# Decay-table semaphores, the sync queue's tail order and the placement of the early score masking on the vector engine

A Trainium2 kernel in raw Bass, reviewed for correctness before it was run.

## The reference

~~~python
import numpy as np
import jax
import jax.numpy as jnp
def _softmax(x, axis=-1):
    return jax.nn.softmax(x, axis=axis)
def _gelu(x):
    return jax.nn.gelu(x, approximate=True)
def _silu(x):
    return jax.nn.silu(x)
def _sigmoid(x):
    return jax.nn.sigmoid(x)
def _layernorm(x, axis=-1, eps=1e-05):
    m = jnp.mean(x, axis=axis, keepdims=True)
    v = jnp.var(x, axis=axis, keepdims=True)
    return (x - m) / jnp.sqrt(v + eps)
def _scatter_add(tgt, idx, src, axis=0):
    return tgt.at[idx].add(src)
def _segment_sum(src, seg, n):
    return jax.ops.segment_sum(src, seg, n)
kernel_name = 'mk_seq_postln_d1_jaxref_r8_9eb48a'
def setup_inputs(seed: int=0):
    np.random.seed(seed)
    _w = jnp.asarray
    def _L0_attn_setup():
        import jax, jax.numpy as jnp
        import numpy as np
        H = 32
        D = 64
        BS = 32
        LAYER_IDX = 0
        NUM_LAYERS = 32
        EPS = 1e-05
        def _decay_buffers():
            base = 1.0 / 2.0 ** (8.0 / H)
            rate = base ** (jnp.arange(H, dtype=jnp.float32) + 1.0)
            factor = 1.0 - LAYER_IDX / (NUM_LAYERS - 1 + 1e-05) + 1e-05
            slope = (rate * factor)[:, None, None]
            r = jnp.arange(BS, dtype=jnp.float32) + 1.0
            query_decay = jnp.exp(-slope * r[:, None])
            key_decay = jnp.exp(-slope * (BS - r[:, None]))
            dd = r[:, None] - r[None, :]
            dd = slope * dd[None, :, :]
            dd = jnp.where(dd >= 0, -dd, -jnp.inf)
            diagonal_decay = jnp.exp(dd)[None]
            block_decay = jnp.exp(-slope * BS)
            return (slope, query_decay, key_decay, diagonal_decay, block_decay)
        def _rmsnorm(x, w):
            v = jnp.mean(x.astype(jnp.float32) ** 2, axis=-1, keepdims=True)
            return (x * jax.lax.rsqrt(v + EPS)).astype(x.dtype) * w
        key = jax.random.key(seed)
        ks = jax.random.split(key, 4)
        b, s, hid = (2, 512, 256)
        return {'hidden_states': jax.random.normal(ks[0], (b, s, hid), jnp.float32), 'qkv_w': jax.random.normal(ks[1], (3 * H * D, hid), jnp.float32) * 0.02, 'out_w': jax.random.normal(ks[2], (hid, H * D), jnp.float32) * 0.02, 'gate_w': jax.random.normal(ks[3], (H * D, hid), jnp.float32) * 0.02, 'norm_w': jnp.ones((H * D,), jnp.float32)}
    _L0_attn_in = _L0_attn_setup()
    def _L0_ffn_setup():
        import jax, jax.numpy as jnp
        import numpy as np
        E, K, H, F = (64, 6, 256, 96)
        G, KG = (8, 4)
        SHARED_F = 96
        SCALE = 2.5
        T = 2 * 128
        CAP = 2 * (T * K // E)
        def _grouped_topk(logits, bias):
            scores = jax.nn.sigmoid(logits.astype(jnp.float32))
            scores_b = scores + bias[None, :]
            gs = scores_b.reshape(-1, G, E // G)
            group_scores = jnp.sum(jax.lax.top_k(gs, 2)[0], axis=-1)
            gidx = jax.lax.top_k(group_scores, KG)[1]
            rows = jnp.arange(group_scores.shape[0])[:, None]
            group_mask = jnp.zeros_like(group_scores).at[rows, gidx].set(1.0)
            score_mask = jnp.repeat(group_mask, E // G, axis=-1) > 0
            tmp = jnp.where(score_mask, scores_b, -jnp.inf)
            topk_ids = jax.lax.top_k(tmp, K)[1]
            topk_w = jnp.take_along_axis(scores, topk_ids, axis=-1)
            topk_w = topk_w / jnp.sum(topk_w, axis=-1, keepdims=True)
            return (topk_w * SCALE, topk_ids)
        def _routed_moe(x, topk_w, topk_ids, w_gate, w_up, w_down):
            Tn = x.shape[0]
            flat_e = topk_ids.reshape(-1)
            order = jnp.argsort(flat_e)
            se = flat_e[order]
            pos = jnp.arange(Tn * K) - jnp.searchsorted(se, se, side='left')
            tok = order // K
            valid = pos < CAP
            slot = jnp.where(valid, pos, CAP)
            buf = jnp.zeros((E, CAP + 1, H), x.dtype).at[se, slot].set(x[tok])[:, :CAP]
            h = jax.nn.silu(jnp.einsum('ech,ehf->ecf', buf, w_gate)) * jnp.einsum('ech,ehf->ecf', buf, w_up)
            out = jnp.einsum('ecf,efh->ech', h, w_down)
            gathered = out[se, jnp.minimum(pos, CAP - 1)] * valid.astype(x.dtype)[:, None]
            w = topk_w.reshape(-1)[order].astype(x.dtype)[:, None]
            return jax.ops.segment_sum(gathered * w, tok, num_segments=Tn)
        key = jax.random.key(seed)
        ks = jax.random.split(key, 9)
        s = 0.02
        return dict(hidden_states=jax.random.normal(ks[0], (2, 128, H), jnp.float32), gate_w=jax.random.normal(ks[1], (H, E), jnp.float32) * s, bias=jax.random.normal(ks[2], (E,), jnp.float32) * s, w_gate=jax.random.normal(ks[3], (E, H, F), jnp.float32) * s, w_up=jax.random.normal(ks[4], (E, H, F), jnp.float32) * s, w_down=jax.random.normal(ks[5], (E, F, H), jnp.float32) * s, ws_gate=jax.random.normal(ks[6], (H, SHARED_F), jnp.float32) * s, ws_up=jax.random.normal(ks[7], (H, SHARED_F), jnp.float32) * s, ws_down=jax.random.normal(ks[8], (SHARED_F, H), jnp.float32) * s)
    _L0_ffn_in = _L0_ffn_setup()
    _d = {'L0_attn_hidden_states': _L0_attn_in['hidden_states'], 'L0_attn_qkv_w': _L0_attn_in['qkv_w'], 'L0_attn_out_w': _L0_attn_in['out_w'], 'L0_attn_gate_w': _L0_attn_in['gate_w'], 'L0_attn_norm_w': _L0_attn_in['norm_w'], 'L0_ffn_gate_w': _L0_ffn_in['gate_w'], 'L0_ffn_bias': _L0_ffn_in['bias'], 'L0_ffn_w_gate': _L0_ffn_in['w_gate'], 'L0_ffn_w_up': _L0_ffn_in['w_up'], 'L0_ffn_w_down': _L0_ffn_in['w_down'], 'L0_ffn_ws_gate': _L0_ffn_in['ws_gate'], 'L0_ffn_ws_up': _L0_ffn_in['ws_up'], 'L0_ffn_ws_down': _L0_ffn_in['ws_down']}
    _x0 = _d['L0_attn_hidden_states']
    _d['L0_attn_hidden_states'] = jax.random.normal(jax.random.fold_in(jax.random.key(seed), 1), (16, 256, 256), dtype=_x0.dtype)
    del _x0
    return _d
def reference(L0_attn_hidden_states, L0_attn_qkv_w, L0_attn_out_w, L0_attn_gate_w, L0_attn_norm_w, L0_ffn_gate_w, L0_ffn_bias, L0_ffn_w_gate, L0_ffn_w_up, L0_ffn_w_down, L0_ffn_ws_gate, L0_ffn_ws_up, L0_ffn_ws_down):
    def _L0_attn_ref(hidden_states, qkv_w, out_w, gate_w, norm_w):
        import jax, jax.numpy as jnp
        import numpy as np
        H = 32
        D = 64
        BS = 32
        LAYER_IDX = 0
        NUM_LAYERS = 32
        EPS = 1e-05
        def _decay_buffers():
            base = 1.0 / 2.0 ** (8.0 / H)
            rate = base ** (jnp.arange(H, dtype=jnp.float32) + 1.0)
            factor = 1.0 - LAYER_IDX / (NUM_LAYERS - 1 + 1e-05) + 1e-05
            slope = (rate * factor)[:, None, None]
            r = jnp.arange(BS, dtype=jnp.float32) + 1.0
            query_decay = jnp.exp(-slope * r[:, None])
            key_decay = jnp.exp(-slope * (BS - r[:, None]))
            dd = r[:, None] - r[None, :]
            dd = slope * dd[None, :, :]
            dd = jnp.where(dd >= 0, -dd, -jnp.inf)
            diagonal_decay = jnp.exp(dd)[None]
            block_decay = jnp.exp(-slope * BS)
            return (slope, query_decay, key_decay, diagonal_decay, block_decay)
        def _rmsnorm(x, w):
            v = jnp.mean(x.astype(jnp.float32) ** 2, axis=-1, keepdims=True)
            return (x * jax.lax.rsqrt(v + EPS)).astype(x.dtype) * w
        b, s, hid = hidden_states.shape
        nb = s // BS
        _, qd, kd, dd, bd = _decay_buffers()
        qkv = jax.nn.silu(hidden_states @ qkv_w.T)
        qkv = qkv.reshape(b, s, H, 3 * D)
        q, k, v = jnp.split(qkv, 3, axis=-1)
        def to_blocks(t):
            return t.transpose(0, 2, 1, 3).reshape(b, H, nb, BS, D).transpose(2, 0, 1, 3, 4)
        qb, kb, vb = (to_blocks(q), to_blocks(k), to_blocks(v))
        qd_ = qd[None]
        kd_ = kd[None]
        bd_ = bd[None]
        def step(state, blk):
            qi, ki, vi = blk
            aw = jnp.einsum('bhid,bhjd->bhij', qi, ki) * dd
            intra = jnp.einsum('bhij,bhjd->bhid', aw, vi)
            inter = jnp.einsum('bhid,bhde->bhie', qi * qd_, state)
            new_state = state * bd_ + jnp.einsum('bhsd,bhse->bhde', ki * kd_, vi)
            return (new_state, intra + inter)
        state0 = jnp.zeros((b, H, D, D), hidden_states.dtype)
        _, ys = jax.lax.scan(step, state0, (qb, kb, vb))
        attn = ys.transpose(1, 2, 0, 3, 4).reshape(b, H, s, D)
        attn = attn.transpose(0, 2, 1, 3).reshape(b, s, H * D)
        attn = _rmsnorm(attn, norm_w)
        gate = jax.nn.sigmoid(hidden_states @ gate_w.T)
        return gate * attn @ out_w.T
    def _L0_ffn_ref(hidden_states, gate_w, bias, w_gate, w_up, w_down, ws_gate, ws_up, ws_down):
        import jax, jax.numpy as jnp
        import numpy as np
        E, K, H, F = (64, 6, 256, 96)
        G, KG = (8, 4)
        SHARED_F = 96
        SCALE = 2.5
        T = 2 * 128
        CAP = 2 * (T * K // E)
        def _grouped_topk(logits, bias):
            scores = jax.nn.sigmoid(logits.astype(jnp.float32))
            scores_b = scores + bias[None, :]
            gs = scores_b.reshape(-1, G, E // G)
            group_scores = jnp.sum(jax.lax.top_k(gs, 2)[0], axis=-1)
            gidx = jax.lax.top_k(group_scores, KG)[1]
            rows = jnp.arange(group_scores.shape[0])[:, None]
            group_mask = jnp.zeros_like(group_scores).at[rows, gidx].set(1.0)
            score_mask = jnp.repeat(group_mask, E // G, axis=-1) > 0
            tmp = jnp.where(score_mask, scores_b, -jnp.inf)
            topk_ids = jax.lax.top_k(tmp, K)[1]
            topk_w = jnp.take_along_axis(scores, topk_ids, axis=-1)
            topk_w = topk_w / jnp.sum(topk_w, axis=-1, keepdims=True)
            return (topk_w * SCALE, topk_ids)
        def _routed_moe(x, topk_w, topk_ids, w_gate, w_up, w_down):
            Tn = x.shape[0]
            flat_e = topk_ids.reshape(-1)
            order = jnp.argsort(flat_e)
            se = flat_e[order]
            pos = jnp.arange(Tn * K) - jnp.searchsorted(se, se, side='left')
            tok = order // K
            valid = pos < CAP
            slot = jnp.where(valid, pos, CAP)
            buf = jnp.zeros((E, CAP + 1, H), x.dtype).at[se, slot].set(x[tok])[:, :CAP]
            h = jax.nn.silu(jnp.einsum('ech,ehf->ecf', buf, w_gate)) * jnp.einsum('ech,ehf->ecf', buf, w_up)
            out = jnp.einsum('ecf,efh->ech', h, w_down)
            gathered = out[se, jnp.minimum(pos, CAP - 1)] * valid.astype(x.dtype)[:, None]
            w = topk_w.reshape(-1)[order].astype(x.dtype)[:, None]
            return jax.ops.segment_sum(gathered * w, tok, num_segments=Tn)
        orig_shape = hidden_states.shape
        x = hidden_states.reshape(-1, H)
        router_logits = x @ gate_w
        topk_w, topk_ids = _grouped_topk(router_logits, bias)
        y = _routed_moe(x, topk_w, topk_ids, w_gate, w_up, w_down)
        shared = jax.nn.silu(x @ ws_gate) * (x @ ws_up) @ ws_down
        return (y + shared).reshape(orig_shape)
    x = L0_attn_hidden_states
    x = _layernorm(x + _L0_attn_ref(x, L0_attn_qkv_w, L0_attn_out_w, L0_attn_gate_w, L0_attn_norm_w), axis=-1)
    x = _layernorm(x + _L0_ffn_ref(x, L0_ffn_gate_w, L0_ffn_bias, L0_ffn_w_gate, L0_ffn_w_up, L0_ffn_w_down, L0_ffn_ws_gate, L0_ffn_ws_up, L0_ffn_ws_down), axis=-1)
    return x
_drawn_inputs = setup_inputs
def setup_inputs(seed=0):
    import zlib
    import numpy as np
    out = dict(_drawn_inputs(seed))
    spreads = {'L0_attn_norm_w': (1.0, 0.2)}
    factors = {'L0_ffn_gate_w': 8.0,
     'L0_ffn_bias': 8.0,
     'L0_ffn_w_gate': 8.0,
     'L0_ffn_w_up': 8.0,
     'L0_ffn_w_down': 8.0,
     'L0_ffn_ws_gate': 5.553,
     'L0_ffn_ws_up': 5.493,
     'L0_ffn_ws_down': 5.476}
    for name, (base, spread) in spreads.items():
        noise = np.random.default_rng([zlib.crc32(name.encode()), seed]).standard_normal(out[name].shape)
        drawn = base * np.exp(spread * noise) if base else spread * noise
        out[name] = jnp.asarray(drawn.astype(out[name].dtype))
    for name, factor in factors.items():
        out[name] = (out[name] * factor).astype(out[name].dtype)
    return out
~~~

## The kernel before

This version passed the check below.

Parts that the change does not touch are left out, as marked.

~~~python
import concourse.bass as bass
from concourse import mybir
from contextlib import ExitStack
F32 = mybir.dt.float32
F16 = mybir.dt.float16
U32 = mybir.dt.uint32
ALU = mybir.AluOpType
ACT = mybir.ActivationFunctionType
P = 128
SEQS, T, HID = 16, 256, 256
TOK = SEQS * T
HEADS, HD = 32, 64
INNER = HEADS * HD
QH = 4
NQ = HEADS // QH
STEPS = SEQS * NQ
NT = T // P
NC = HID // P
QW, GW, OW = NC * 3 * 256, NC * 256, 2 * HID
PREP = QW + GW + OW
W_SCALE = 1024.0
EPS = 1e-5
EXP, TOPK, GROUPS, TOPG, FF = 64, 6, 8, 4, 96
CAP = 2 * ((2 * 128) * TOPK // EXP)
ROUTE_SCALE = 2.5
PAIRS = EXP // 2
ROW = HID + EXP
BANDS = 112
BAND = 64
NEG = -1e30
FAR = 8192.0
RING = 8
AHEAD = 6
OUTBUF = 4
PAIR_W = 2 * 2 * NC * FF + 2 * HID
FIN = 2
FINALS = TOK // P // FIN
FACT = 4
SH = 256
LN1_LINKS, ROUTE_LINKS, FIND_LINKS = 3, 14, 5
PARTS = 4
PART = NC * 256
EARLY = 3
# ... lines 44 to 49 left out
def wait(eng, sem, value):
    if not (isinstance(value, int) and value <= 0):
        eng.wait_ge(sem, value)
def wait_apart(eng, passed, *waits):
# ... lines 54 to 66 left out
def block_kernel(nc, x, xT, wprep, normw, decay, eye, tri, w_router, bias2, w_shared, w_shared_down,
                 w_experts, w_down, slot_consts, out):
    grows = nc.dram_tensor("gather_rows", (TOK, ROW), F32, kind="Internal").ap()
    sums = nc.dram_tensor("sums", (2 * TOK + P, HID), F32, kind="Internal").ap()
    x_t = x.rearrange("(b t p) n -> b p t n", t=NT, p=P)
    xT_t = xT.rearrange("(c p) (b n) -> b p c n", p=P, b=SEQS)
    tiles = grows.rearrange("(j p) n -> j p n", p=P)[:, :, 0:HID]
    rows_t = grows.rearrange("(b t p) n -> b p t n", t=NT, p=P)
    with ExitStack() as ctx:
        def sb(name, shape, dt=F32):
            return ctx.enter_context(nc.sbuf_tensor(f"sb_{name}", shape, dt))
        def sem(name):
            return ctx.enter_context(nc.semaphore(name))
        W = sb("W", [P, 2 * NQ * (QW + GW)], F16)
# ... lines 81 to 83 left out
        D = sb("D", [P, NQ, QH * T])
        nw = sb("nw", [P, HEADS // 2])
        xs = sb("xs", [P, NC * T])
        xh = sb("xh", [P, 2 * NC * T], F16)
        xl = sb("xl", [P, 2 * NC * T], F16)
# ... lines 89 to 97 left out
        S = sb("S", [P, QH, T + P])
# ... lines 99 to 165 left out
            return flat[0:parts, at[-2]:at[-1]].rearrange("p (s n) -> p s n", s=bufs)
        xg = carve(BANDS, RING, ROW)
        wo = carve(BANDS, OUTBUF, HID)
        xgT = carve(P, 2, NC * BANDS).rearrange("p s (c n) -> p s c n", c=NC)
        mhs, mh, mhT = carve(BANDS, 2, FF), carve(BANDS, 2, FF), carve(FF, 2, BANDS)
        shs = carve(FF, 2, P)
        W32 = W[:, :].bitcast(F32)
        D1 = D[:, :, :].rearrange("p q n -> p (q n)")
        shared_at = TOK // P * HID
        in_d = NQ * QH * T // PAIR_W
        ring = [D1[:, r * PAIR_W:(r + 1) * PAIR_W] for r in range(in_d)]
        ring += [W32[:, shared_at + r * PAIR_W:shared_at + (r + 1) * PAIR_W] for r in range(RING - in_d)]
        ring_gu = [s[:, 0:4 * NC * FF].rearrange("p (e c n) -> p e c n", e=2, c=NC) for s in ring]
        ring_d = [s[0:FF, 4 * NC * FF:PAIR_W].rearrange("p (e n) -> p e n", e=2) for s in ring]
        CHUNK = FIN * HID
        f0 = [D1[:, c * CHUNK:(c + 1) * CHUNK].rearrange("p (k n) -> p k n", k=FIN) for c in range(FINALS)]
        f1 = [W32[:, shared_at + c * CHUNK:shared_at + (c + 1) * CHUNK].rearrange("p (k n) -> p k n", k=FIN) for c in range(FINALS)]
        shared = W32[:, 0:shared_at].rearrange("p (t n) -> p t n", n=HID)
        fo = [shared[:, c * FIN:(c + 1) * FIN, :] for c in range(FINALS)]
        rest = W32[:, shared_at + (RING - in_d) * PAIR_W:]
        x1s = rest[:, 0:RING * HID].rearrange("p (s n) -> p s n", s=RING)
        a = RING * HID
        sxT = rest[:, a:a + 2 * NC * P].rearrange("p (s c n) -> p s c n", s=2, c=NC)
        a += 2 * NC * P
        sh = rest[0:FF, a:a + OUTBUF * P].rearrange("p (s n) -> p s n", s=OUTBUF)
        pQ, pK, pV, pG, pS0, pS1, pC, pO = [
            ctx.enter_context(nc.psum_tensor(n, [P, 512], F32))
            for n in ("pQ", "pK", "pV", "pG", "pS0", "pS1", "pC", "pO")]
        pT, pH, pHT, pDn = [pQ, pG], [pK, pS0], [pC, pO], [pV, pS1]
        s_dve_passed, s_pool_passed = sem("s_dve_passed"), sem("s_pool_passed")
        s_const = sem("s_const")
        s_init = sem("s_init")
        s_tri = sem("s_tri")
        s_nwin, s_nw = sem("s_nwin"), sem("s_nw")
        s_mhalf = sem("s_mhalf")
        s_part = [sem(f"s_part{i}") for i in range(PARTS)]
        s_stage = [sem(f"s_stage{i}") for i in range(2)]
        s_decay = [sem(f"s_decay{i}") for i in range(2)]
        s_wh, s_wl = sem("s_wh"), sem("s_wl")
        s_xin = sem("s_xin")
        s_xh = sem("s_xh")
        s_x = sem("s_x")
        s_xn = sem("s_xn")
        s_q, s_k, s_v, s_g = sem("s_q"), sem("s_k"), sem("s_v"), sem("s_g")
        s_qe, s_ke, s_ve, s_ge = sem("s_qe"), sem("s_ke"), sem("s_ve"), sem("s_ge")
        s_ql = sem("s_ql")
        s_q2 = sem("s_q2")
        s_k2 = sem("s_k2")
        s_S = sem("s_S")
        s_Sm = sem("s_Sm")
        s_C = sem("s_C")
        s_y = sem("s_y")
        s_yh, s_yl = sem("s_yh"), sem("s_yl")
        s_sq = sem("s_sq")
        s_acc = sem("s_acc")
        s_D = sem("s_D")
        s_oe = sem("s_oe")
        s_ss, s_sse = sem("s_ss"), sem("s_sse")
        s_rstd1 = sem("s_rstd1")
        s_ln1 = sem("s_ln1")
        s_z = sem("s_z")
        s_var, s_rstd2 = sem("s_var"), sem("s_rstd2")
        s_x1 = sem("s_x1")
        s_T, s_x1T = sem("s_T"), sem("s_x1T")
        s_r, s_th = sem("s_r"), sem("s_th")
        s_route = sem("s_route")
        s_mask, s_w = sem("s_mask"), sem("s_w")
        s_tile = [sem(f"s_tile{i}") for i in range(RING)]
        s_sho = sem("s_sho")
        s_cum, s_cume = sem("s_cum"), sem("s_cume")
        s_find = sem("s_find")
        s_rows = sem("s_rows")
        s_zero = sem("s_zero")
        s_ids, s_idp, s_idx = sem("s_ids"), sem("s_idp"), sem("s_idx")
        s_slots = sem("s_slots")
        s_gcol = sem("s_gcol")
        s_ring = [sem(f"s_ring{i}") for i in range(RING)]
        s_gath = [sem(f"s_gath{i}") for i in range(RING)]
        s_mT, s_xgT = sem("s_mT"), sem("s_xgT")
        s_mgu, s_mhs, s_mh = sem("s_mgu"), sem("s_mhs"), sem("s_mh")
        s_mht, s_mhT = sem("s_mht"), sem("s_mhT")
        s_md, s_wo = sem("s_md"), sem("s_wo")
        s_sc = sem("s_sc")
        s_fl = [sem(f"s_fl{i}") for i in range(FINALS)]
        s_fadd, s_fst, s_fag = sem("s_fadd"), sem("s_fst"), sem("s_fag")
        s_fv, s_frs, s_nm, s_fo, s_out = sem("s_fv"), sem("s_frs"), sem("s_nm"), sem("s_fo"), sem("s_out")
        block = ctx.enter_context(nc.Block())
        HALF = [(0, 64), (64, 128)]
        def has(g):
            return not isinstance(g, int) or 0 <= g < STEPS
        def sequences(eng, step):
            for q in range(NQ):
                step(0, q)
            with eng.Fori(1, SEQS) as b:
                for q in range(NQ):
                    step(b, q)
            for q in range(NQ):
                step(SEQS, q)
        def behind(b):
            return not (isinstance(b, int) and b == 0)
        @block.sync
        def _(sp):
            def load_weights(Q):
                if Q >= 2:
                    sp.wait_ge(s_wl, parts_split(Q - 2, PARTS))
                sp.dma_start(stage[:, Q % 2, :], wprep[Q]).then_inc(s_stage[Q % 2], 16)
            def load_decays(Q):
                sp.dma_start(D[:, Q, :], decay[Q]).then_inc(s_decay[Q % 2], 16)
            sp.dma_start(xs[:, :].rearrange("p (c n) -> p c n", c=NC), xT_t[0]).then_inc(s_xin, 16)
            for i in range(PARTS):
                sp.dma_start(stage[:, 0, i * PART:(i + 1) * PART], wprep[0][:, i * PART:(i + 1) * PART]).then_inc(s_part[i], 16)
            sp.dma_start(nw[:, :], normw).then_inc(s_nwin, 16)
            sp.dma_start(stage[:, 0, PARTS * PART:PREP], wprep[0][:, PARTS * PART:PREP]).then_inc(s_stage[0], 16)
            load_weights(1)
            load_decays(0)
            load_weights(2)
            load_decays(1)
            small = [(ident[:, :], eye), (triu32[:, :], tri), (wr[:, :, :], w_router), (b2[:, :, :], bias2),
                     (wsh[:, :, :], w_shared), (wsd[:, :], w_shared_down), (slotc[:, :], slot_consts)]
            sp.wait_ge(s_x, 1)
            sp.dma_start(xs[:, :].rearrange("p (c n) -> p c n", c=NC), xT_t[1]).then_inc(s_xin, 16)
            load_decays(2)
            for Q in range(3, NQ):
                load_weights(Q)
                load_decays(Q)
            for dst, src in small:
                sp.dma_start(dst, src).then_inc(s_const, 16)
            sp.wait_ge(s_init, 1)
            for i in range(2):
                sp.dma_start(sums[TOK * i:TOK * (i + 1), :].rearrange("(p k) n -> p (k n)", p=P).rearrange("p (r m) -> p r m", m=HID),
                             zeros[:, :].unsqueeze(1).broadcast_to([P, TOK // P, HID])).then_inc(s_zero, 16)
            sp.dma_start(sums[2 * TOK:2 * TOK + P, :], zeros[:, :]).then_inc(s_rows, 16)
            def sequence(b):
                if not (isinstance(b, int) and b == SEQS):
                    sp.wait_ge(s_x, b + 1)
                    ahead = (b + 1) % SEQS
                    sp.dma_start(xs[:, :].rearrange("p (c n) -> p c n", c=NC),
                                 xT_t[bass.ds(ahead, 1)].rearrange("o p c n -> (o p) c n")).then_inc(s_xin, 16)
                sp.wait_ge(s_z, b)
                sp.dma_start(xn[:, :, :], x_t[bass.ds(b - 1, 1)].rearrange("o p t n -> (o p) t n")).then_inc(s_xn, 16)
                sp.wait_ge(s_w, b)
                sp.dma_start(rows_t[bass.ds(b - 1, 1)].rearrange("o p t n -> (o p) t n"), xr[:, :, :]).then_inc(s_rows, 16)
            with sp.Fori(1, SEQS) as b:
                sequence(b)
            def load_pair(p, r):
                one = bass.ds(p, 1)
                sp.dma_start(ring[r][:, 0:4 * NC * FF], w_experts[one].rearrange("o p n -> (o p) n")).then_inc(s_ring[r], 16)
                sp.dma_start(ring[r][0:FF, 4 * NC * FF:PAIR_W], w_down[one].rearrange("o p n -> (o p) n")).then_inc(s_ring[r], 16)
            def load_tile(j, r):
                sp.dma_start(x1s[:, r, :], tiles[bass.ds(j, 1)].rearrange("o p n -> (o p) n")).then_inc(s_tile[r], 16)
            sp.wait_ge(s_g, STEPS)
            for r in range(in_d, RING):
                load_pair(r, r)
            sp.wait_ge(s_rows, 16 * SEQS)
            for r in range(RING):
                load_tile(r, r)
            sp.wait_ge(s_Sm, 2 * STEPS)
            for r in range(in_d):
                load_pair(r, r)
            sequence(SEQS)
            sp.wait_ge(s_rows, 16 * (SEQS + 1))
            with sp.Fori(0, PAIRS // RING - 1) as i:
                for r in range(RING):
                    before = RING * i + r
                    sp.wait_ge(s_md, before + 1)
                    load_pair(before + RING, r)
                    sp.wait_ge(s_sho, before + 1)
                    load_tile(before + RING, r)
            parts = [a.rearrange("(c k p) n -> c p k n", p=P, k=FIN) for a in (sums[0:TOK, :], sums[TOK:2 * TOK, :], out)]
            sp.wait_ge(s_sc, 16 * PAIRS)
            sp.wait_ge(s_sho, TOK // P)
            for c in range(FINALS):
                sp.dma_start(f0[c], parts[0][c]).then_inc(s_fl[c], 16)
                sp.dma_start(f1[c], parts[1][c]).then_inc(s_fl[c], 16)
            for c in range(FINALS):
                sp.wait_ge(s_fo, c + 1)
                sp.dma_start(parts[2][c], fo[c]).then_inc(s_out, 16)
            sp.wait_ge(s_out, 16 * FINALS)
        @block.tensor
        def _(pe):
            def group(dst, terms, **kw):
                for i, (a, m) in enumerate(terms):
                    last = nc.tensor.matmul(dst, a, m, start=(i == 0), stop=(i == len(terms) - 1), **kw)
                return last
            PASSES = [(0, 0), (1, 0), (0, 1)]
            def tokens(b, part, c, t0, n):
                at = (b % 2) * (NC * T) + (c * T + t0)
                return (xh, xl)[part][:, bass.ds(at, n)]
            def weights(part, q, col, n):
                return Wv[:, part, q, col:col + n]
            def transposed(b, q, bank, cols):
                for u in range(2):
                    last = group(bank[:, u * T:(u + 1) * T],
                                 [(weights(w, q, cols(c) + u * P, P), tokens(b, t, c, 0, T))
                                  for c in range(NC) for w, t in PASSES])
                return last
            def weights_split(b, q, part):
                if isinstance(b, int) and b == 0:
                    pe.wait_ge(s_wl, parts_split(q, part))
            def project_q(b, q, g):
                weights_split(b, q, 0)
                if q == 0:
                    pe.wait_ge(s_x, b + 1)
                wait(pe, s_qe, g)
                transposed(b, q, pQ, lambda c: c * 256).then_inc(s_q, 1)
# ... lines 371 to 451 left out
            def bank_of_attention(b, q):
                done = {2: s_sse, 3: s_x1T, 4: s_th, 6: s_cume}.get(q)
                if behind(b) and done is not None:
                    pe.wait_ge(done, b)
            def step(b, q):
                g = b * NQ + q
                if isinstance(b, int) and b == 0 and q == NQ - 1:
                    pe.wait_ge(s_const, 16 * 7)
                    pe.wait_ge(s_tri, 1)
                if isinstance(b, int) and b == SEQS and q >= 2:
                    piece(b, q, STEPS)
                    return
                if has(g):
                    project_q(b, q, g)
                    project_k(b, q, g)
                if has(g - 2):
                    bank_of_attention(b, q)
                    attention((q - 2) % NQ, g - 2)
                if has(g):
                    project_v(b, q, g)
                    project_gate(b, q, g)
                if has(g - 1):
                    scores((q - 1) % NQ, g - 1, 0)
                if has(g - 2):
                    output(b, (q - 2) % NQ, g - 2)
                if has(g - 1):
                    scores((q - 1) % NQ, g - 1, 1)
                if behind(b):
# ... lines 480 to 485 left out
            def transpose_tokens(p, r):
                pe.wait_ge(s_tile[r], 16 * (p // RING + 1) if isinstance(p, int) else p * 2 + (16 - 2 * r))
                pe.wait_ge(s_gath[r], 16 * (p // RING + 1) if isinstance(p, int) else p * 2 + (16 - 2 * r))
                wait(pe, s_xgT, p - 1)
                for c in range(NC):
# ... lines 491 to 495 left out
            def gate_up(p, r):
                pe.wait_ge(s_xgT, p + 1)
                pe.wait_ge(s_ring[r], 32 * (p // RING + 1) if isinstance(p, int) else p * 4 + (32 - 4 * r))
                wait(pe, s_mh, p - 1)
                for c in range(NC):
# ... lines 501 to 519 left out
            def pairs(i):
                for r in range(RING):
                    p = RING * i + r
                    if not (isinstance(p, int) and p == PAIRS - 1):
                        transpose_tokens(p + 1, (r + 1) % RING)
                    gate_up(p, r)
                    if not (isinstance(p, int) and p < 1):
                        transpose_inner(p - 1, (r - 1) % RING)
                    if not (isinstance(p, int) and p < 2):
                        down(p - 2, (r - 2) % RING)
            pe.wait_ge(s_ke, STEPS)
# ... lines 531 to 542 left out
        def _(act):
            def split_weights(Q, parts=range(PARTS + 1)):
# ... lines 545 to 547 left out
                for n, (a, z_) in enumerate(split_ranges(Q)):
                    if n not in parts:
                        continue
                    if Q == 0:
                        act.wait_ge(s_part[n], 16)
                    nc.scalar.activation(Wv[:, 0, Q, a:z_], stage[:, i, a:z_], ACT.Copy, scale=W_SCALE).then_inc(s_wh, 1)
                if PARTS not in parts:
                    return
                if Q == 0:
# ... lines 557 to 604 left out
            def step(b, q):
                g = b * NQ + q
                if behind(b):
                    piece(b, q)
                early = isinstance(b, int) and b == 0 and q + 1 < EARLY
                if isinstance(b, int) and b == 0 and EARLY <= q + 1 < NQ:
                    split_weights(q + 1)
                if has(g):
                    act_q(q, g)
                if early:
                    split_weights(q + 1, (0, 1))
                if has(g - 2):
                    act_y(g - 2)
                if has(g):
                    act_k(q, g)
                    if early:
                        split_weights(q + 1, (2,))
                    act_v(q, g)
                    if early:
                        split_weights(q + 1, (3, PARTS))
                    act_gate(q, g)
            act.wait_ge(s_xin, 16)
            nc.scalar.activation(xh[:, 0:NC * T], xs[:, :], ACT.Copy).then_inc(s_xh, 1)
            split_weights(0)
            sequences(act, step)
# ... lines 630 to 635 left out
            def pairs(i):
                for r in range(RING):
                    p = RING * i + r
                    if not (isinstance(p, int) and p == PAIRS - 1):
                        evacuate(p + 1, (r + 1) % RING)
                    act.wait_ge(s_mgu, p + 1)
                    wait(act, s_mh, p - 1)
                    nc.scalar.activation(mhs[:, r % 2, :], pH[r % 2][0:BANDS, 0:FF], ACT.Silu)
                    nc.scalar.activation(shs[:, r % 2, :], pH[r % 2][0:FF, SH:SH + P], ACT.Silu).then_inc(s_mhs, 1)
                    if not (isinstance(p, int) and p < 1):
                        evacuate_inner(p - 1, (r - 1) % RING)
            def evacuate_inner(p, r):
# ... lines 648 to 663 left out
        def _(dve):
            def split_weights(Q, parts=range(PARTS + 1)):
                i = Q % 2
                for n, (a, z_) in enumerate(split_ranges(Q)):
                    if n not in parts:
                        continue
                    dve.wait_ge(s_wh, parts_split(Q, n))
                    nc.vector.scalar_tensor_tensor(Wv[:, 1, Q, a:z_], stage[:, i, a:z_], W_SCALE, Wv[:, 0, Q, a:z_],
                                                   ALU.mult, ALU.subtract).then_inc(s_wl, 1)
                if PARTS not in parts:
                    return
                dve.wait_ge(s_wh, parts_split(Q, PARTS))
                for u in range(2):
                    a = QW + GW + u * HID
                    cols = slice(u * HID, (u + 1) * HID)
                    last = nc.vector.scalar_tensor_tensor(Wo[:, 1, Q, cols], stage[:, i, a:a + HID],
                                                          nw[:, 2 * Q + u:2 * Q + u + 1], Wo[:, 0, Q, cols],
                                                          ALU.mult, ALU.subtract)
                last.then_inc(s_wl, 1)
            def gate(q, h):
                dve.wait_ge(s_C, h + 1)
                dve.wait_ge(s_ge, h + 1)
                nc.vector.scalar_tensor_tensor(y32[:, :], gt[q % 2][:, :], 1.0, pC[:, :], ALU.add, ALU.mult).then_inc(s_y, 1)
            def low_y(h):
                dve.wait_ge(s_yh, h + 1)
                nc.vector.tensor_tensor(yl[:, :], y32[:, :], yh[:, :], ALU.subtract).then_inc(s_yl, 1)
            def low_q(q, g):
                dve.wait_ge(s_qe, g + 1)
                h, l = q2h[q % 2], q2l[q % 2]
                nc.vector.tensor_tensor(l[0:64, :, 0, :], q32[0:64, :, :], h[0:64, :, 0, :], ALU.subtract)
                nc.vector.tensor_tensor(l[64:128, :, 1, :], q32[64:128, :, :], h[64:128, :, 1, :], ALU.subtract).then_inc(s_ql, 1)
                dve.wait_ge(s_ql, g + 1)
                nc.vector.tensor_copy(l[64:128, :, 0, :], l[0:64, :, 0, :])
                nc.vector.tensor_copy(l[0:64, :, 1, :], l[64:128, :, 1, :]).then_inc(s_q2, 1)
            def low_k(q, g):
                dve.wait_ge(s_ke, g + 1)
                k = k2[q % 2]
                nc.vector.tensor_tensor(k[64:128, :, 0, :], k32[0:64, :, :], k[0:64, :, 0, :], ALU.subtract)
                nc.vector.tensor_tensor(k[64:128, :, 1, :], k32[64:128, :, :], khB[64:128, :, :], ALU.subtract).then_inc(s_k2, 1)
            def decayed(b, q, h, u):
                dve.wait_ge(s_S, 2 * h + u + 1)
                if isinstance(b, int) and u == 0 and b == 0:
                    dve.wait_ge(s_decay[q % 2], 16 * (q // 2 + 1))
                d = D[:, q, :].rearrange("p (h n) -> p h n", h=QH)[:, 2 * u:2 * u + 2, :]
                nc.vector.tensor_tensor(S[:, 2 * u:2 * u + 2, 0:T], pS0[:, :].rearrange("p (h n) -> p h n", h=2), d, ALU.mult)
                nc.vector.tensor_tensor(S[:, 2 * u:2 * u + 2, T:T + P], pS1[:, 0:2 * P].rearrange("p (h n) -> p h n", h=2),
                                        d[:, :, 0:P], ALU.mult).then_inc(s_Sm, 1)
            def norm_sums(b):
                f = (2 * W_SCALE) ** 2
                dve.wait_ge(s_ss, b)
                nc.vector.tensor_scalar(ssv[:, :], pC[:, 0:NT], f / INNER, f * EPS, ALU.mult, ALU.add).then_inc(s_sse, 1)
            def residual(b):
                chain = Chain(dve, s_ln1, LN1_LINKS * (b - 1), s_dve_passed)
                dve.wait_ge(s_oe, b)
                dve.wait_ge(s_rstd1, b)
                dve.wait_ge(s_xn, 16 * b)
                for t in range(NT):
                    last = nc.vector.scalar_tensor_tensor(z[:, t, :], o32[:, t, :], rstd1[:, t:t + 1], xn[:, t, :], ALU.mult, ALU.add)
                last.then_inc(s_z, 1)
                dve.wait_ge(s_z, b + 1)
                for t in range(NT):
                    last = nc.vector.bn_stats(st6[:, 0, t, :], z[:, t, :])
                chain.link(last)
                for t in range(NT):
                    last = nc.vector.bn_aggr(mv[:, t, :], st6[:, 0, t, :])
                chain.link(last)
                last = nc.vector.tensor_scalar(vv[:, 0:NT], mv[:, 0:NT, 1], EPS, None, ALU.add)
                chain.link(last)
                nc.vector.tensor_copy(ssv[:, :], vv[:, 0:NT]).then_inc(s_var, 1)
                assert chain.n == LN1_LINKS
            def normed(b):
                dve.wait_ge(s_rstd2, b)
                dve.wait_ge(s_rows, 16 * b)
                for t in range(NT):
                    last = nc.vector.tensor_scalar(xr[:, t, 0:HID], z[:, t, :], mv[:, t, 0:1], rstd2[:, t:t + 1],
                                                   ALU.subtract, ALU.mult)
                last.then_inc(s_x1, 1)
            route = {}
            def route_scores(b):
                chain = route["chain"] = Chain(dve, s_route, ROUTE_LINKS * (b - 1), s_dve_passed)
# ... lines 744 to 798 left out
            def fill_slots(b):
                chain = Chain(dve, s_find, FIND_LINKS * (b - 1), s_dve_passed)
                chain.link(nc.vector.tensor_copy(carry[:, :], cumb[:, T - 1:T]))
                chain.link(nc.vector.tensor_copy(foundf[:, :], found[:, :]))
                chain.link(nc.vector.tensor_scalar(pen[:, :], foundf[:, :], float(T), FAR, ALU.is_ge, ALU.mult))
                chain.link(nc.vector.scalar_tensor_tensor(cand[:, :], foundf[:, :], first[:, 0:1], pen[:, :], ALU.add, ALU.add))
                nc.vector.tensor_tensor(ids[:, 0:CAP], ids[:, 0:CAP], cand[:, :], ALU.min)
                chain.link(nc.vector.tensor_scalar(first[:, :], first[:, :], float(T), None, ALU.add))
                assert chain.n == FIND_LINKS, chain.n
            def step(b, q):
                g = b * NQ + q
                if isinstance(b, int) and b == 0 and q == NQ - 1:
                    dve.wait_ge(s_const, 16 * 7)
                    nc.vector.tensor_copy(triu[:, :], triu32[:, :]).then_inc(s_tri, 1)
                    dve.wait_ge(s_mhalf, 2)
                    nc.vector.tensor_copy(cumb[:, T:T + CAP], vals[:, :])
                if behind(b):
                    if q == 2:
                        norm_sums(b)
                        evacuate_output(b)
                        residual(b)
                    if q == 4:
                        route_scores(b)
                    if q == 5:
                        route_groups(b)
                        route_experts(b)
                    if q == 6:
                        running_counts(b)
                        search(b)
                    if q == 7:
                        fill_slots(b)
                        route_weights(b)
                early = isinstance(b, int) and b == 0 and q + 1 < EARLY
                if isinstance(b, int) and b == 0 and EARLY <= q + 1 < NQ:
                    split_weights(q + 1)
                if has(g - 2):
                    gate((q - 2) % NQ, g - 2)
                if has(g):
                    low_q(q, g)
                if early:
                    split_weights(q + 1, (0, 1))
                if has(g - 2):
                    low_y(g - 2)
                if behind(b) and q == 2:
                    normed(b)
                if has(g - 1):
                    decayed(b, (q - 1) % NQ, g - 1, 0)
                if early:
                    split_weights(q + 1, (2,))
                if has(g):
                    low_k(q, g)
                if has(g - 1):
                    decayed(b, (q - 1) % NQ, g - 1, 1)
                if early:
                    split_weights(q + 1, (3, PARTS))
                if isinstance(b, int) and b == 0 and q == NQ - 1:
                    dve.wait_ge(s_decay[q % 2], 16 * (q // 2 + 1))
                if isinstance(b, int) and b == SEQS and q == 1:
                    nc.vector.memset(wo, 0.0)
            nc.vector.memset(zeros[:, :], 0.0).then_inc(s_init, 1)
            nc.vector.memset(z[:, :, :], 0.0).then_inc(s_z, 1)
            for a, value in ((ones[:, :], 1.0), (gs[:, :, :], NEG), (carry[:, :], 0.0), (first[:, :], 0.0),
                             (ids[:, :], 4 * FAR)):
                nc.vector.memset(a, value)
            dve.wait_ge(s_xh, 1)
            nc.vector.tensor_tensor(xl[:, 0:NC * T], xs[:, :], xh[:, 0:NC * T], ALU.subtract).then_inc(s_x, 1)
            dve.wait_ge(s_nwin, 16)
            nc.vector.tensor_scalar(nw[:, :], nw[:, :], W_SCALE, None, ALU.mult).then_inc(s_nw, 1)
            split_weights(0)
            sequences(dve, step)
            chain = Chain(dve, s_slots, 0)
            nc.vector.scalar_tensor_tensor(idss[:, :], ids[:, :], region, dummy, ALU.add, ALU.min)
            chain.link(nc.vector.tensor_scalar(idsg[:, :], ids[:, :], float(TOK - 1), None, ALU.min))
            for dst, src in ((bandg, idsg), (bands, idss)):
                for e, (a, z_) in enumerate(((0, BAND), (BAND, BANDS))):
                    last = nc.vector.tensor_scalar(dst[:, a:z_], src[:, 0:z_ - a], pick[:, e:e + 1], None, ALU.mult)
            last.then_inc(s_ids, 1)
            dve.wait_ge(s_idp, 1)
            nc.vector.tensor_copy(gidx[:, :], pC[0:BANDS, 0:PAIRS])
            nc.vector.tensor_copy(sidx[:, :], pO[0:BANDS, 0:PAIRS]).then_inc(s_idx, 1)
            dve.wait_ge(s_idx, 1)
            def gather_column(p, r):
                nc.vector.tensor_copy(gcol[:, r:r + 1], gidx[:, bass.ds(p, 1)]).then_inc(s_gcol, 1)
            def weigh(p, r):
                dve.wait_ge(s_md, p + 1)
                wait(dve, s_sc, 16 * (p + 1 - OUTBUF))
                for e in range(2):
                    a = BAND * e
                    last = nc.vector.tensor_scalar(wo[a:a + CAP, r % OUTBUF, :], pDn[r % 2][a:a + CAP, 0:HID],
                                                   xg[a:a + CAP, r, bass.ds(2 * p + (HID + e), 1)], None, ALU.mult)
                last.then_inc(s_wo, 1)
                nc.vector.tensor_tensor(shared[:, bass.ds(p, 1), :].rearrange("p o n -> p (o n)"), pDn[r % 2][:, SH:SH + HID],
                                        x1s[:, r, :], ALU.add).then_inc(s_sho, 1)
            def pairs(i):
                for r in range(RING):
# ... lines 894 to 898 left out
                    nc.vector.tensor_tensor(mh[:, r % 2, :], mhs[:, r % 2, :], pH[r % 2][0:BANDS, FF:2 * FF],
                                            ALU.mult).then_inc(s_mh, 1)
                    nc.vector.tensor_copy(scol[:, r:r + 1], sidx[:, bass.ds(p, 1)])
                    if not (isinstance(p, int) and p < 2):
                        weigh(p - 2, (r - 2) % RING)
                    if not (isinstance(p, int) and p + AHEAD >= PAIRS):
                        gather_column(p + AHEAD, (r + AHEAD) % RING)
            for p in range(AHEAD):
# ... lines 907 to 944 left out
        def _(pool):
            def split_tokens(b):
                at = (b % 2) * (NC * T)
                waits = [(s_xin, 16 * (b + 1))]
                if not (isinstance(b, int) and b < 2):
                    waits.append((s_g, NQ * (b - 1)))
                wait_apart(pool, s_pool_passed, *waits)
                nc.gpsimd.tensor_copy(xh[:, bass.ds(at, NC * T)], xs[:, :]).then_inc(s_xh, 1)
                pool.wait_ge(s_xh, b + 1)
                nc.gpsimd.tensor_tensor(xl[:, bass.ds(at, NC * T)], xs[:, :], xh[:, bass.ds(at, NC * T)], ALU.subtract).then_inc(s_x, 1)
            def add_squares(b, q, h):
                if q == 0:
# ... lines 957 to 962 left out
            def step(b, q):
                g = b * NQ + q
                last_b = isinstance(b, int) and b == SEQS
                if behind(b) and q == 2:
                    pool.wait_ge(s_sse, b)
                    nc.gpsimd.tensor_tensor(rstd1[:, :], ssv[:, :], mhalf[:, 0:NT], ALU.pow).then_inc(s_rstd1, 1)
                    pool.wait_ge(s_var, b)
                    nc.gpsimd.tensor_tensor(rstd2[:, 0:NT], vv[:, 0:NT], mhalf[:, 0:NT], ALU.pow).then_inc(s_rstd2, 1)
                if has(g - 2):
                    add_squares(b, (q - 2) % NQ, g - 2)
                if q == 3 and not last_b:
                    split_tokens(b + 1)
            nc.gpsimd.memset(mhalf[:, :], -0.5).then_inc(s_mhalf, 1)
            nc.gpsimd.iota(vals[:, :], [[1, CAP]], base=1, channel_multiplier=0, allow_small_or_imprecise_dtypes=True).then_inc(s_mhalf, 1)
            sequences(pool, step)
            def gather(p, r):
                wait_apart(pool, s_pool_passed, (s_gcol, p + 1), (s_wo, p + 1 - RING))
                nc.gpsimd.indirect_dma_start(xg[:, r, :], None, grows[:, :],
                                             bass.IndirectOffsetOnAxis(ap=gcol[:, r:r + 1], axis=0)).then_inc(s_gath[r], 16)
            def pairs(i):
                for r in range(RING):
                    p = RING * i + r
                    if not (isinstance(p, int) and p + AHEAD >= PAIRS):
                        gather(p + AHEAD, (r + AHEAD) % RING)
                    wait_apart(pool, s_pool_passed, (s_wo, p + 1), (s_sc, 16 * p))
                    nc.gpsimd.indirect_dma_start(sums[:, :], bass.IndirectOffsetOnAxis(ap=scol[:, r:r + 1], axis=0),
                                                 wo[:, r % OUTBUF, :], None, compute_op=ALU.add).then_inc(s_sc, 16)
            pool.wait_ge(s_rows, 16 * (SEQS + 1))
            for p in range(AHEAD):
                gather(p, p)
# ... lines 993 to 1000 left out
def kernel(**inputs):
# ... lines 1002 to 1011 left out
    dist = np.arange(T)[None, :] - np.arange(P)[:, None]
    decay = np.where(dist >= 0, np.exp(-slope.astype(np.float64)[:, None, None] * np.maximum(dist, 0)), 0.0).astype(np.float32)
    decay = decay.reshape(NQ, QH, P, T).transpose(0, 2, 1, 3).reshape(NQ, P, QH * T)
    tri = np.concatenate([np.triu(np.ones((P, P), np.float32)), np.ones((P, T - P), np.float32)], axis=1)
    e = np.arange(EXP)
# ... lines 1017 to 1021 left out
    arrays = {
# ... lines 1023 to 1025 left out
        "normw": a["L0_attn_norm_w"].reshape(HEADS // 2, P).T,
        "decay": decay,
        "eye": np.eye(P, dtype=np.float32),
        "tri": tri,
# ... lines 1030 to 1039 left out
    aps = {k: nc.dram_tensor(k, v.shape, mybir.dt.from_np(v.dtype), kind="ExternalInput").ap() for k, v in arrays.items()}
    out = nc.dram_tensor("out", (TOK, HID), F32, kind="ExternalOutput").ap()
    block_kernel(nc, **aps, out=out)
    r = run_bass_kernel_spmd(nc, [arrays], core_ids=[0])
    return r.results[0]["out"].reshape(SEQS, T, HID)
~~~

## The change

Each of the eight decay tables gets its own DMA semaphore, so the vector engine waits for exactly the table it is about to read. The per-sequence work of the sync queue is split into `load_tokens` and `store_rows`. The last sequence's residual input can then be fetched right after the loop instead of behind the expert prefetches. In the start-up steps, where weights are still being split, the first half of the masked scores is evacuated before the next query work and the weight splits, which frees the score banks for the tensor engine sooner.

~~~diff
--- before.py
+++ after.py
@@ -199,9 +199,9 @@
         s_nwin, s_nw = sem("s_nwin"), sem("s_nw")
         s_mhalf = sem("s_mhalf")
         s_part = [sem(f"s_part{i}") for i in range(PARTS)]
         s_stage = [sem(f"s_stage{i}") for i in range(2)]
-        s_decay = [sem(f"s_decay{i}") for i in range(2)]
+        s_decay = [sem(f"s_decay{i}") for i in range(NQ)]
         s_wh, s_wl = sem("s_wh"), sem("s_wl")
         s_xin = sem("s_xin")
         s_xh = sem("s_xh")
         s_x = sem("s_x")
@@ -269,9 +269,9 @@
                 if Q >= 2:
                     sp.wait_ge(s_wl, parts_split(Q - 2, PARTS))
                 sp.dma_start(stage[:, Q % 2, :], wprep[Q]).then_inc(s_stage[Q % 2], 16)
             def load_decays(Q):
-                sp.dma_start(D[:, Q, :], decay[Q]).then_inc(s_decay[Q % 2], 16)
+                sp.dma_start(D[:, Q, :], decay[Q]).then_inc(s_decay[Q], 16)
             sp.dma_start(xs[:, :].rearrange("p (c n) -> p c n", c=NC), xT_t[0]).then_inc(s_xin, 16)
             for i in range(PARTS):
                 sp.dma_start(stage[:, 0, i * PART:(i + 1) * PART], wprep[0][:, i * PART:(i + 1) * PART]).then_inc(s_part[i], 16)
             sp.dma_start(nw[:, :], normw).then_inc(s_nwin, 16)
@@ -294,20 +294,22 @@
             for i in range(2):
                 sp.dma_start(sums[TOK * i:TOK * (i + 1), :].rearrange("(p k) n -> p (k n)", p=P).rearrange("p (r m) -> p r m", m=HID),
                              zeros[:, :].unsqueeze(1).broadcast_to([P, TOK // P, HID])).then_inc(s_zero, 16)
             sp.dma_start(sums[2 * TOK:2 * TOK + P, :], zeros[:, :]).then_inc(s_rows, 16)
-            def sequence(b):
-                if not (isinstance(b, int) and b == SEQS):
-                    sp.wait_ge(s_x, b + 1)
-                    ahead = (b + 1) % SEQS
-                    sp.dma_start(xs[:, :].rearrange("p (c n) -> p c n", c=NC),
-                                 xT_t[bass.ds(ahead, 1)].rearrange("o p c n -> (o p) c n")).then_inc(s_xin, 16)
+            def load_tokens(b):
                 sp.wait_ge(s_z, b)
                 sp.dma_start(xn[:, :, :], x_t[bass.ds(b - 1, 1)].rearrange("o p t n -> (o p) t n")).then_inc(s_xn, 16)
+            def store_rows(b):
                 sp.wait_ge(s_w, b)
                 sp.dma_start(rows_t[bass.ds(b - 1, 1)].rearrange("o p t n -> (o p) t n"), xr[:, :, :]).then_inc(s_rows, 16)
             with sp.Fori(1, SEQS) as b:
-                sequence(b)
+                sp.wait_ge(s_x, b + 1)
+                ahead = (b + 1) % SEQS
+                sp.dma_start(xs[:, :].rearrange("p (c n) -> p c n", c=NC),
+                             xT_t[bass.ds(ahead, 1)].rearrange("o p c n -> (o p) c n")).then_inc(s_xin, 16)
+                load_tokens(b)
+                store_rows(b)
+            load_tokens(SEQS)
             def load_pair(p, r):
                 one = bass.ds(p, 1)
                 sp.dma_start(ring[r][:, 0:4 * NC * FF], w_experts[one].rearrange("o p n -> (o p) n")).then_inc(s_ring[r], 16)
                 sp.dma_start(ring[r][0:FF, 4 * NC * FF:PAIR_W], w_down[one].rearrange("o p n -> (o p) n")).then_inc(s_ring[r], 16)
@@ -321,9 +323,9 @@
                 load_tile(r, r)
             sp.wait_ge(s_Sm, 2 * STEPS)
             for r in range(in_d):
                 load_pair(r, r)
-            sequence(SEQS)
+            store_rows(SEQS)
             sp.wait_ge(s_rows, 16 * (SEQS + 1))
             with sp.Fori(0, PAIRS // RING - 1) as i:
                 for r in range(RING):
                     before = RING * i + r
@@ -702,9 +704,9 @@
                 nc.vector.tensor_tensor(k[64:128, :, 1, :], k32[64:128, :, :], khB[64:128, :, :], ALU.subtract).then_inc(s_k2, 1)
             def decayed(b, q, h, u):
                 dve.wait_ge(s_S, 2 * h + u + 1)
                 if isinstance(b, int) and u == 0 and b == 0:
-                    dve.wait_ge(s_decay[q % 2], 16 * (q // 2 + 1))
+                    dve.wait_ge(s_decay[q], 16)
                 d = D[:, q, :].rearrange("p (h n) -> p h n", h=QH)[:, 2 * u:2 * u + 2, :]
                 nc.vector.tensor_tensor(S[:, 2 * u:2 * u + 2, 0:T], pS0[:, :].rearrange("p (h n) -> p h n", h=2), d, ALU.mult)
                 nc.vector.tensor_tensor(S[:, 2 * u:2 * u + 2, T:T + P], pS1[:, 0:2 * P].rearrange("p (h n) -> p h n", h=2),
                                         d[:, :, 0:P], ALU.mult).then_inc(s_Sm, 1)
@@ -832,17 +834,19 @@
                 if isinstance(b, int) and b == 0 and EARLY <= q + 1 < NQ:
                     split_weights(q + 1)
                 if has(g - 2):
                     gate((q - 2) % NQ, g - 2)
+                if has(g - 1) and early:
+                    decayed(b, (q - 1) % NQ, g - 1, 0)
                 if has(g):
                     low_q(q, g)
                 if early:
                     split_weights(q + 1, (0, 1))
                 if has(g - 2):
                     low_y(g - 2)
                 if behind(b) and q == 2:
                     normed(b)
-                if has(g - 1):
+                if has(g - 1) and not early:
                     decayed(b, (q - 1) % NQ, g - 1, 0)
                 if early:
                     split_weights(q + 1, (2,))
                 if has(g):
@@ -851,9 +855,9 @@
                     decayed(b, (q - 1) % NQ, g - 1, 1)
                 if early:
                     split_weights(q + 1, (3, PARTS))
                 if isinstance(b, int) and b == 0 and q == NQ - 1:
-                    dve.wait_ge(s_decay[q % 2], 16 * (q // 2 + 1))
+                    dve.wait_ge(s_decay[q], 16)
                 if isinstance(b, int) and b == SEQS and q == 1:
                     nc.vector.memset(wo, 0.0)
             nc.vector.memset(zeros[:, :], 0.0).then_inc(s_init, 1)
             nc.vector.memset(z[:, :, :], 0.0).then_inc(s_z, 1)
~~~

## The check

The check is the build for the chip, then a run in the instruction-level simulator with its race detector on. The run must end, and the outputs must be finite and agree with the reference within bounds. The ways it can end:

A. it passes
B. a data race: two accesses to the same memory (SBUF, PSUM or DRAM) that nothing orders, a PSUM bank conflict among them
C. a semaphore race: a wait that different increments can meet, or an increment or clear that is not ordered with a wait and can change what the wait sees
D. deadlock or hang: instructions wait on each other for ever, whether the build finds the cycle, the simulator stops, or the run times out
E. NaN or inf turns up in an output or on the way
F. wrong values: finite, but they differ from the reference by more than the check allows
G. a read of memory that was never written or still holds another tile's data, or an access out of bounds
H. the build refuses the kernel: no space, an operand or instruction that the hardware rules do not allow, or a check of the builder such as low-precision accumulation
I. the chip stops the program with an error

## The review, before the run

**Decay semaphores.** `load_decays(Q)` now increments `s_decay[Q]` by 16, once per Q.
- With `b` the integer 0, `decayed` runs at q=1..7 on tables 0..6 and waits `s_decay[q] >= 16`. Table 7 is first read at trip 1, q=0, where no wait is emitted. It is covered by `dve.wait_ge(s_decay[q], 16)` at b=0, q=7. All eight loads are therefore waited for once, and later reads follow in vector-engine order.
- The old pairing let two loads in flight share one counter. The Trainium skill, "DMA: Bandwidth & Descriptors", warns that increments of a later DMA can then fill an earlier wait. The new form removes that.
- Every use shown is converted. A leftover `q % 2` use in an omitted part would be a fault, but D has no other visible reader in this phase.
- Reuse of D by `ring` still follows `sp.wait_ge(s_Sm, 2 * STEPS)`, which comes after every decay wait.

**Semaphore count.** The visible list totals 127 before and 133 after, with FINALS = 16 and RING = 8. The Trainium skill's overview gives 256 per core. Any reserve held by the builder is not shown, so a small doubt remains.

**Moved `decayed(…, 0)`.** This place deserves the least trust, because an in-order engine now blocks on `s_S` before it runs `low_q` and `split_weights(q + 1, (0, 1))`.
- `early` holds only for b=0 and q=0 or 1. At q=0, `has(-1)` is false, so the only moved call is `decayed(0, 0, 0, 0)` at q=1. The guards `and early` and `and not early` are complementary, so no call is lost or doubled. For a loop variable or b=SEQS, `early` is false.
- The call waits `s_S >= 1`, raised by `scores(0, 0, 0)`. On the tensor engine that follows the q, k, v and gate projections of g=1.
- Those projections need the split of Q=1. The vector engine finished all five parts of it in step 0: `(0, 1)`, `(2,)`, `(3, PARTS)`.
- `project_q` needs `s_qe >= 1`, from ScalarE's step 0. By the same one-step pattern, the k, v and gate banks also need only step-0 evacuations.
- The scores of g=0 need `low_q(0)` and `low_k(0)`, also step 0. Nothing on the path needs the delayed `low_q(1)` or the Q=2 split, so no cycle forms.
- `load_decays(0)` is issued ahead of every `s_wl` wait on the sync queue, so the decay wait cannot close a cycle either.
- The second score half reuses pS0/pS1 only after `s_Sm`, which now rises earlier. The order of `s_Sm` increments, u=0 then u=1, is unchanged.
- S, pS0, pS1 and D do not overlap what `low_q` touches, so swapping the two creates no same-engine hazard. Attention on step g-2 precedes scores of g-1 in tensor order, so `s_S` still protects S. At g=1 there is no earlier attention.

**`load_tokens(SEQS)` moved forward.**
- It waits `s_z >= 16`. The memset gives 1 and `residual(1..15)` gives 15, so the previous reader of `xn` is done.
- `residual(15)` had already waited `s_xn >= 240`, so the previous DMA write is done too. The new load brings `s_xn` to 256, the value `residual(16)` waits for.
- `store_rows(15)` ahead of it waits `s_w >= 15`, which comes after `residual(15)`. The new position adds no real blocking.
- `xn` has no visible alias with D, W or the expert ring.

**`store_rows(SEQS)` kept late.** It waits `s_w >= 16`. The preceding `s_Sm >= 512` is reached at b=SEQS, q=0. `normed(16)` needs `s_rows >= 256`: 16 from the dummy-row store plus 15 × 16. `load_tile` needs the same 256. The final wait for 272 needs the sixteenth store. All are met.

**Loop body.** The xs prefetch keeps its waits and its 15 trips, and the old guard was always true inside the loop. Indices, shapes, dtypes and arithmetic are unchanged, so the numerics match the passing version.

Chances: A 91%, B 2%, C 1%, D 3%, E 0.5%, F 0.5%, G 0.5%, H 1%, I 0.5%.

Forecast: A.

## The result

The version passed the check.

## An earlier try

An earlier version of this change failed with a semaphore race:

~~~text
SemaphoreRace: DVE (I-3730) waits for semaphore $114 s_decay0 >= 16, which can be met by SP (I-60) (incremented it to 16) and also by SP (I-66) (incremented it to 32): on hardware the wait may pass after either.
~~~

From that version to this one:

~~~diff
--- before.py
+++ after.py
@@ -194,19 +194,19 @@
         pT, pH, pHT, pDn = [pQ, pG], [pK, pS0], [pC, pO], [pV, pS1]
         s_dve_passed, s_pool_passed = sem("s_dve_passed"), sem("s_pool_passed")
         s_const = sem("s_const")
         s_init = sem("s_init")
         s_tri = sem("s_tri")
         s_nwin, s_nw = sem("s_nwin"), sem("s_nw")
         s_mhalf = sem("s_mhalf")
         s_part = [sem(f"s_part{i}") for i in range(PARTS)]
         s_stage = [sem(f"s_stage{i}") for i in range(2)]
-        s_decay = [sem(f"s_decay{i}") for i in range(2)]
+        s_decay = [sem(f"s_decay{i}") for i in range(NQ)]
         s_wh, s_wl = sem("s_wh"), sem("s_wl")
         s_xin = sem("s_xin")
         s_xh = sem("s_xh")
         s_x = sem("s_x")
         s_xn = sem("s_xn")
         s_q, s_k, s_v, s_g = sem("s_q"), sem("s_k"), sem("s_v"), sem("s_g")
         s_qe, s_ke, s_ve, s_ge = sem("s_qe"), sem("s_ke"), sem("s_ve"), sem("s_ge")
         s_ql = sem("s_ql")
         s_q2 = sem("s_q2")
@@ -264,19 +264,19 @@
         def behind(b):
             return not (isinstance(b, int) and b == 0)
         @block.sync
         def _(sp):
             def load_weights(Q):
                 if Q >= 2:
                     sp.wait_ge(s_wl, parts_split(Q - 2, PARTS))
                 sp.dma_start(stage[:, Q % 2, :], wprep[Q]).then_inc(s_stage[Q % 2], 16)
             def load_decays(Q):
-                sp.dma_start(D[:, Q, :], decay[Q]).then_inc(s_decay[Q % 2], 16)
+                sp.dma_start(D[:, Q, :], decay[Q]).then_inc(s_decay[Q], 16)
             sp.dma_start(xs[:, :].rearrange("p (c n) -> p c n", c=NC), xT_t[0]).then_inc(s_xin, 16)
             for i in range(PARTS):
                 sp.dma_start(stage[:, 0, i * PART:(i + 1) * PART], wprep[0][:, i * PART:(i + 1) * PART]).then_inc(s_part[i], 16)
             sp.dma_start(nw[:, :], normw).then_inc(s_nwin, 16)
             sp.dma_start(stage[:, 0, PARTS * PART:PREP], wprep[0][:, PARTS * PART:PREP]).then_inc(s_stage[0], 16)
             load_weights(1)
             load_decays(0)
             load_weights(2)
             load_decays(1)
@@ -699,19 +699,19 @@
                 nc.vector.tensor_copy(l[0:64, :, 1, :], l[64:128, :, 1, :]).then_inc(s_q2, 1)
             def low_k(q, g):
                 dve.wait_ge(s_ke, g + 1)
                 k = k2[q % 2]
                 nc.vector.tensor_tensor(k[64:128, :, 0, :], k32[0:64, :, :], k[0:64, :, 0, :], ALU.subtract)
                 nc.vector.tensor_tensor(k[64:128, :, 1, :], k32[64:128, :, :], khB[64:128, :, :], ALU.subtract).then_inc(s_k2, 1)
             def decayed(b, q, h, u):
                 dve.wait_ge(s_S, 2 * h + u + 1)
                 if isinstance(b, int) and u == 0 and b == 0:
-                    dve.wait_ge(s_decay[q % 2], 16 * (q // 2 + 1))
+                    dve.wait_ge(s_decay[q], 16)
                 d = D[:, q, :].rearrange("p (h n) -> p h n", h=QH)[:, 2 * u:2 * u + 2, :]
                 nc.vector.tensor_tensor(S[:, 2 * u:2 * u + 2, 0:T], pS0[:, :].rearrange("p (h n) -> p h n", h=2), d, ALU.mult)
                 nc.vector.tensor_tensor(S[:, 2 * u:2 * u + 2, T:T + P], pS1[:, 0:2 * P].rearrange("p (h n) -> p h n", h=2),
                                         d[:, :, 0:P], ALU.mult).then_inc(s_Sm, 1)
             def norm_sums(b):
                 f = (2 * W_SCALE) ** 2
                 dve.wait_ge(s_ss, b)
                 nc.vector.tensor_scalar(ssv[:, :], pC[:, 0:NT], f / INNER, f * EPS, ALU.mult, ALU.add).then_inc(s_sse, 1)
             def residual(b):
@@ -850,19 +850,19 @@
                 if early:
                     split_weights(q + 1, (2,))
                 if has(g):
                     low_k(q, g)
                 if has(g - 1):
                     decayed(b, (q - 1) % NQ, g - 1, 1)
                 if early:
                     split_weights(q + 1, (3, PARTS))
                 if isinstance(b, int) and b == 0 and q == NQ - 1:
-                    dve.wait_ge(s_decay[q % 2], 16 * (q // 2 + 1))
+                    dve.wait_ge(s_decay[q], 16)
                 if isinstance(b, int) and b == SEQS and q == 1:
                     nc.vector.memset(wo, 0.0)
             nc.vector.memset(zeros[:, :], 0.0).then_inc(s_init, 1)
             nc.vector.memset(z[:, :, :], 0.0).then_inc(s_z, 1)
             for a, value in ((ones[:, :], 1.0), (gs[:, :, :], NEG), (carry[:, :], 0.0), (first[:, :], 0.0),
                              (ids[:, :], 4 * FAR)):
                 nc.vector.memset(a, value)
             dve.wait_ge(s_xh, 1)
             nc.vector.tensor_tensor(xl[:, 0:NC * T], xs[:, :], xh[:, 0:NC * T], ALU.subtract).then_inc(s_x, 1)
~~~

## Which parts matter

Each of these was run through the same check:

- the change without its part at lines 203 to 203 (from `s_decay = [sem(f"s_decay{i}") for i in range(2)]`) of the kernel before: was refused by the build ("IndexError: list index out of range /   line 1046, in kernel: block_kernel(nc, **aps, out=out) /   line 266, in block_kernel: @block.sync")

## Why

**The decay semaphores decide this case.** The earlier try differs from this version only in them. It already had `decayed(…, 0)` moved and `load_tokens(SEQS)` pulled forward, and it failed on `s_decay0 >= 16`.

With the pairing `s_decay[Q % 2]`, the first two increments of `s_decay0` come from `load_decays(0)` (to 16) and `load_decays(2)` (to 32). The vector engine's wait with `16 * (q // 2 + 1)` equal to 16 on the even semaphore is the one for table 0. That is `decayed(0, 0, 0, 0)`, called at b=0, q=1.

On the sync queue the order is `load_decays(0)`, `load_weights(2)`, `load_decays(1)`, `sp.wait_ge(s_x, 1)`, the xs load, `load_decays(2)`. None of the waits there depends on the vector engine having read table 0, so the second increment may arrive before the wait has passed.

**Why the kernel before passed with the same pairing.** This step is an inference from the code. There, at q=1, the vector engine ran `split_weights(q + 1, (0, 1))` before the decay wait.
- That split waits for ScalarE's split of Q=2, which reads what `load_weights(2)` brought. `load_weights(2)` stands after `load_decays(0)` on the sync queue.
- If the detector takes a completed later load on that queue as proof of the earlier one, the wait for 16 was already settled.
- The same holds at q=2, where `split_weights(3)` precedes the wait for table 1.

Moving `decayed` ahead of the split removed that evidence and left the wait open to either increment. The detector's own rule is not shown.

**Why it holds now.** `load_decays(Q)` increments `s_decay[Q]` once, and the waits are `dve.wait_ge(s_decay[q], 16)`. Only one DMA can meet each wait. Tables 0 to 6 are waited for at q=1 to 7, and table 7 by the wait at the end of b=0, q=7. Small slips here:
- The list left at two entries gives `IndexError: list index out of range`; this was run.
- The last wait left as `s_decay[q % 2], 16 * (q // 2 + 1)` would ask `s_decay[1]` for 64 while it only ever reaches 16, and would hang (not run).

**The moved masking cannot deadlock.** At b=0, q=1 the waiter `decayed` now stands before `low_q(1)` and the first splits of Q=2 on the vector engine. The holder, `scores(0, 0, 0)`, stands on the tensor engine after the four projections of g=1. Those need the split of Q=1, which the vector engine finished in step 0, and bank evacuations that the printed step orders place in step 0. Nothing on that path needs what the vector engine has put off. The complementary guards keep at most one such call per step. The pass closes the parts of this path that lie in omitted lines.

**`load_tokens(SEQS)` reuses one counter safely.** It waits `s_z >= 16`: one from the memset and fifteen from `residual(1..15)`. `residual(15)` had already waited `s_xn >= 240`, so the sixteenth increment cannot meet an earlier wait. On the sync queue it also stands behind `store_rows(15)`, whose wait for `s_w >= 15` the review places after `residual(15)`; the increment of `s_w` lies in omitted lines.

**`store_rows(SEQS)` stays satisfiable.** The waits before it ask for `s_rows >= 256`, which is the dummy store plus fifteen row stores. The wait for 272 stands after it.

**Not settled.** No run took out the moved `decayed` or the moved `load_tokens` alone, and none shows whether either saves time. The removed-part run tests only the list length, not the race.

## On a chip

The race detector's pass covers ordering in the simulator's model. The Trainium skill's "DMA: Bandwidth & Descriptors" says that completion is not in order per issuing engine, and asks for one semaphore per in-flight slot; the decay tables now follow that. No chip run is shown, so real timing and any gain from the earlier masking stay open.

## The review in hindsight

The forecast A was right. The deciding step on the semaphores was that the old pairing "let two loads in flight share one counter" and that the new form removes it. The earlier try's error names exactly that hazard, on table 0's wait. The trace of the moved `decayed` found that what `scores(0, 0, 0)` needs from the vector and scalar engines was finished in step 0, which answered the deadlock question as far as the printed lines go. The count of 133 semaphores was correct, and the pass removes the doubt left there.

One number is wrong without effect: the review's `s_Sm >= 512` should be 256, since `2 * STEPS` is 2 × 128; the step at which it is reached is right.

There is one real gap. The review treated the new semaphores and the moved call as separate edits and checked the move for blocking and same-engine hazards, not for its effect on the decay wait. It did not ask why the paired semaphores had passed before, or whether the move would make them fail. The code offers a likely answer: the decay wait used to stand after `split_weights(q + 1, (0, 1))`, whose data comes from a load issued after `load_decays(0)`. If that is right, moving the wait ahead of that split is what makes the paired semaphores fail under the detector.

## What to carry to other kernels

When a wait is moved earlier on an engine, list the other waits it now precedes, since one of them may have been what settled a shared counter for the detector. For each wait on a semaphore that several DMAs increment, ask whether different increments can meet it, as when the next DMA can be issued before the wait has passed and before its issuer has waited for the earlier increment; if they can, giving each transfer its own semaphore is one cure. Where successive loads share a counter and are waited for one at a time, check that each load is issued only after a wait on the previous load or on its consumer, as with `s_xn` behind `s_z`, or that another wait has already settled the earlier increment. When a semaphore list is re-indexed, change the list's length, every increment and every wait value together.
